# A change to a kernel

A Trainium2 kernel in raw Bass. Each change is traced through the code before it is run; then its result is given, and at the end why.

## The inputs

From the reference program:

~~~python
kernel_name = 'mk_cond_resid_d2_seqx_r8_5cfb20'
~~~

The reference program's inputs, by name, type and shape:

~~~text
x: float32 [32, 32, 256]
itok_B_0_7: int32 [32]
L0_cond_weights: float32 [8, 32, 32]
L1_cond_Wg: float32 [256, 1024]
L1_cond_Wu: float32 [256, 1024]
L1_cond_Wd: float32 [1024, 256]
L1_cond_Ag: float32 [8, 256, 16]
L1_cond_Bg: float32 [8, 16, 1024]
L1_cond_Au: float32 [8, 256, 16]
L1_cond_Bu: float32 [8, 16, 1024]
L1_cond_Ad: float32 [8, 1024, 16]
L1_cond_Bd: float32 [8, 16, 256]
~~~

## The kernel

This version passes the check below.

~~~python
from contextlib import ExitStack
import concourse.bass as bass
from concourse import mybir
F32 = mybir.dt.float32
F32R = mybir.dt.float32r
I32 = mybir.dt.int32
ALU = mybir.AluOpType
ACT = mybir.ActivationFunctionType
AX = mybir.AxisListType
ENG = mybir.EngineType
def cond_resid_kernel(nc, x, idx, w0, Wg, Wu, Wd, A_in, B_all, A_down, out):
    S, C, D = x.shape
    N, R2, BW = B_all.shape
    R = R2 // 2
    I = Wg.shape[1]
    P = 128
    SG = P // C
    G = S // SG
    K = D // P
    CH = 512
    NC = I // CH
    T = CH // P
    KK = NC * T
    Q = G * NC
    LR = SG * R
    WX = 2 * LR + D
    WARM = 9
    assert 2 * LR == P and SG * C == P and 2 * R == C and BW == 2 * I + D
    with ExitStack() as ctx:
        def sb(name, shape, dt=F32):
            return ctx.enter_context(nc.sbuf_tensor(name, shape, dt))
        def sem(name):
            return ctx.enter_context(nc.semaphore(name))
        def bank(name):
            return ctx.enter_context(nc.psum_tensor(name, [P, 512], F32))
        idx_i = sb("idx_i", [P, S], I32)
        idx_f = sb("idx_f", [P, G, SG])
        own = sb("own", [P, 2 * SG])
        idx_own = sb("idx_own", [P, G])
        n_row = sb("n_row", [P, N])
        act_warm = sb("act_warm", [P, 1])
        onehot = sb("onehot", [P, G, N])
        idx_sel = sb("idx_sel", [P, G, SG])
        ident = sb("ident", [P, P])
        w0_rep = sb("w0_rep", [P, C, N])
        w0_prod = sb("w0_prod", [P, 2, C, N])
        w0_own = sb("w0_own", [P, G, C])
        pe_warm = sb("pe_warm", [P, P])
        w0_diag = sb("w0_diag", [P, G, SG, C])
        x_sb = sb("x_sb", [P, G, D])
        x1 = sb("x1", [P, G, K, P])
        xT = sb("xT", [P, G, 4, P])
        xs_hi = sb("xs_hi", [P, 2, 4, P], F32R)
        xs_lo = sb("xs_lo", [P, 2, 4, P], F32R)
        a_raw = sb("a_raw", [P, 2, N, K, R])
        a_grp = sb("a_grp", [P, 2, K, 2, SG, R])
        xa = sb("xa", [P, 2, 2, SG, 2, R])
        w_raw = sb("w_raw", [P, NC, 2, K, CH])
        w_hi = sb("w_hi", [P, 2, K, I], F32R)
        w_lo = sb("w_lo", [P, 2, K, I], F32R)
        row = sb("row", [P, 1], I32)
        row_bit = sb("row_bit", [P, 1], I32)
        is_lo = sb("is_lo", [P, 1])
        sign_lo = sb("sign_lo", [P, 1])
        b_raw = sb("b_raw", [P, 2, 2 * I])
        bd_raw = sb("bd_raw", [P, 2, D])
        b_grp = sb("b_grp", [P, 2, 2 * I], F32R)
        bd_grp = sb("bd_grp", [P, 2, D], F32R)
        ad_raw = sb("ad_raw", [P, N, KK, R])
        ad_grp = sb("ad_grp", [P, 2, KK, SG, R])
        wd_raw = sb("wd_raw", [P, NC, T, D])
        wdx = sb("wdx", [P, 2, KK, WX], F32R)
        sg = sb("sg", [P, 2, CH])
        h = sb("h", [P, 2, T, P])
        hT_hi = sb("hT_hi", [P, 2, T, P], F32R)
        hT_lo = sb("hT_lo", [P, 2, T, P], F32R)
        xd = sb("xd", [P, SG, 2, R])
        xd_hi = sb("xd_hi", [P, P], F32R)
        xd_lo = sb("xd_lo", [P, P], F32R)
        out_sb = sb("out_sb", [P, 2, D])
        gate_ps = [bank(f"gate_ps{i}") for i in range(2)]
        up_ps = [bank(f"up_ps{i}") for i in range(2)]
        y_ps = [bank(f"y_ps{i}") for i in range(2)]
        hT_ps = bank("hT_ps")
        side_ps = bank("side_ps")
        def l0_at(g):
            return (gate_ps[g] if g < 2 else side_ps)[:, 0:D]
        def x1T_at(g):
            return (up_ps[g] if g < 2 else side_ps)[:, D:D + K * P]
        def a_at(g):
            return (y_ps[g] if g < 2 else side_ps)[:, 0:2 * LR]
        def xaT_at(g):
            return (hT_ps, y_ps[1], side_ps)[min(g, 2)][:, D:D + 2 * P]
        idx_in = sem("idx_in")
        w0_in = sem("w0_in")
        x_in = [sem(f"x_in{i}") for i in range(G // 2)]
        a_in = sem("a_in")
        wg_in = [sem(f"wg_in{c}") for c in range(NC)]
        wu_in = [sem(f"wu_in{c}") for c in range(NC)]
        ad_in = sem("ad_in")
        wd_in = [sem(f"wd_in{c}") for c in range(NC)]
        b_raw_in = [[sem(f"b_raw_in{i}_{c}") for c in range(NC)] for i in range(2)]
        bd_raw_in = [sem(f"bd_raw_in{i}") for i in range(2)]
        b_hi_ready = sem("b_hi_ready")
        b_ready = sem("b_ready")
        bd_hi_ready = sem("bd_hi_ready")
        bd_grp_ready = sem("bd_grp_ready")
        row_ready = sem("row_ready")
        consts_ready = sem("consts_ready")
        out_sent = [sem(f"out_sent{i}") for i in range(2)]
        dve_step = sem("dve_step")
        ident_step = sem("ident_step")
        ident_ready = sem("ident_ready")
        n_row_ready = sem("n_row_ready")
        warm_ready = sem("warm_ready")
        w0_own_ready = sem("w0_own_ready")
        diag_ready = sem("diag_ready")
        l0_done = sem("l0_done")
        x1_ready = sem("x1_ready")
        x1T_done = sem("x1T_done")
        x1T_ready = sem("x1T_ready")
        a_grp_ready = sem("a_grp_ready")
        a_done = sem("a_done")
        xa_ready = sem("xa_ready")
        xaT_done = sem("xaT_done")
        xaT_ready = sem("xaT_ready")
        split_hi = sem("split_hi")
        split_lo = sem("split_lo")
        xs_hi_ready = sem("xs_hi_ready")
        xs_lo_ready = sem("xs_lo_ready")
        x1_hi_ready = sem("x1_hi_ready")
        x1_lo_ready = sem("x1_lo_ready")
        ad_grp_ready = sem("ad_grp_ready")
        ad_hi_ready = sem("ad_hi_ready")
        ad_lo_ready = sem("ad_lo_ready")
        gate_done = sem("gate_done")
        up_done = sem("up_done")
        silu_ready = sem("silu_ready")
        h_ready = sem("h_ready")
        hT_done = sem("hT_done")
        hT_hi_ready = sem("hT_hi_ready")
        hT_lo_ready = sem("hT_lo_ready")
        down_done = sem("down_done")
        xd_ready = sem("xd_ready")
        xdT_done = sem("xdT_done")
        xd_hi_ready = sem("xd_hi_ready")
        xd_lo_ready = sem("xd_lo_ready")
        y_done = sem("y_done")
        out_ready = sem("out_ready")
        def w_chunk(mat, c, arrived):
            cols = slice(c * CH, (c + 1) * CH)
            return (w_raw[:, c, mat], w_hi[:, mat, :, cols], w_lo[:, mat, :, cols], (arrived, 16))
        def b_part(tile, c):
            return tile.rearrange("p (m i) -> p m i", m=2)[:, :, c * CH:(c + 1) * CH]
        WD = slice(LR, LR + D)
        OWN = [(0, 1), (1, 2), (2, 3), (3, 4), (4, 6), (6, 8)]
        splits = [
            w_chunk(0, 0, wg_in[0]),
            w_chunk(1, 0, wu_in[0]),
            w_chunk(0, 1, wg_in[1]),
            w_chunk(1, 1, wu_in[1]),
            (wd_raw[:, 0], wdx[:, 0, 0:T, WD], wdx[:, 1, 0:T, WD], (wd_in[0], 16)),
            (wd_raw[:, 1], wdx[:, 0, T:KK, WD], wdx[:, 1, T:KK, WD], (wd_in[1], 16)),
        ]
        W_SPLIT, WD_SPLIT = {(0, 0): 1, (1, 0): 2, (0, 1): 3, (1, 1): 4}, (5, 6)
        def by_tile(ap):
            return ap.rearrange("q (p k) -> q k p", k=K)
        def ad_cols(g):
            return slice(0, LR) if g % 2 == 0 else slice(LR + D, WX)
        def rank_cols(g):
            return slice(0, LR) if g % 2 == 0 else slice(D, D + LR)
        def out_cols(g):
            return slice(LR, LR + D) if g % 2 == 0 else slice(0, D)
        tok = x.rearrange("(g s) c d -> (s c) g d", g=G)
        out_tok = out.rearrange("(g s) c d -> g (s c) d", g=G)
        block = ctx.enter_context(nc.Block())
        def load_x(eng, i):
            eng.dma_start(x_sb[:, 2 * i:2 * i + 2], tok[:, 2 * i:2 * i + 2]).then_inc(x_in[i], 16)
        def load_w(eng, c):
            for m, (W, arrived) in enumerate(((Wg, wg_in), (Wu, wu_in))):
                eng.dma_start(w_raw[:, c, m], W.rearrange("(p k) i -> p k i", k=K)[:, :, c * CH:(c + 1) * CH]
                              ).then_inc(arrived[c], 16)
        @block.sync
        def _(sp):
            sp.dma_start(idx_i[:], idx.partition_broadcast(P)).then_inc(idx_in, 16)
            load_x(sp, 0)
            load_w(sp, 0)
            sp.wait_ge(idx_in, 16)
            def samples(g):
                _, ns = nc.values_load_multi_w_load_instructions(
                    idx_i[0:1, SG * g:SG * (g + 1)], engines=[ENG.SP], min_val=0, max_val=N - 1,
                    skip_runtime_bounds_check_because="adapter indices are 0..N-1")
                return ns
            def gather_b(g, c, ns):
                if g >= 2:
                    sp.wait_ge(b_ready, NC * (g - 2) + c + 1)
                for s in range(SG):
                    rows = b_part(B_all[bass.ds(ns[s], 1), :, 0:2 * I].rearrange("a r i -> (a r) i"), c)
                    sp.dma_start(b_part(b_raw[s * C:(s + 1) * C, g % 2], c), rows).then_inc(b_raw_in[g % 2][c], 16)
            def gather_bd(g, ns):
                if g >= 2:
                    sp.wait_ge(bd_grp_ready, g - 1)
                for s in range(SG):
                    rows = B_all[bass.ds(ns[s], 1), :, 2 * I:BW].rearrange("a r i -> (a r) i")
                    sp.dma_start(bd_raw[s * C:(s + 1) * C, g % 2], rows).then_inc(bd_raw_in[g % 2], 16)
            def load_wd(c):
                sp.dma_start(wd_raw[:, c].rearrange("p t d -> p (t d)"),
                             Wd.rearrange("(c p t) d -> c p (t d)", c=NC, t=T)[c]).then_inc(wd_in[c], 16)
            def store(g):
                sp.wait_ge(out_ready, g + 1)
                sp.dma_start(out_tok[g], out_sb[:, g % 2]).then_inc(out_sent[g % 2], 16)
            ns = samples(0)
            gather_b(0, 0, ns)
            load_x(sp, 1)
            load_w(sp, 1)
            gather_b(0, 1, ns)
            sp.dma_start(ad_raw[:], A_down).then_inc(ad_in, 16)
            load_wd(0)
            gather_bd(0, ns)
            ns = samples(1)
            gather_b(1, 0, ns)
            load_wd(1)
            gather_b(1, 1, ns)
            gather_bd(1, ns)
            for i in range(2, G // 2):
                load_x(sp, i)
            for g in range(G):
                if g + 2 < G:
                    ns = samples(g + 2)
                    for c in range(NC):
                        gather_b(g + 2, c, ns)
                    gather_bd(g + 2, ns)
                if g >= 2:
                    store(g - 2)
            store(G - 2)
            store(G - 1)
            for b in range(2):
                sp.wait_ge(out_sent[b], 16 * (G // 2))
        @block.gpsimd
        def _(pool):
            pool.memset(ident[:], 0.0).then_inc(ident_step, 1)
            pool.wait_ge(ident_step, 1)
            pool.affine_select(out=ident[:], in_=ident[:], compare_op=ALU.not_equal, fill=1.0, base=0,
                               pattern=[[-1, P]], channel_multiplier=1).then_inc(ident_ready, 1)
            pool.iota(row[:], pattern=[[0, 1]], base=0, channel_multiplier=1).then_inc(row_ready, 1)
            pool.wait_ge(idx_in, 16)
            pool.wait_ge(a_in, 16)
            def adapters(g):
                _, ns = nc.values_load_multi_w_load_instructions(
                    idx_i[0:1, SG * g:SG * (g + 1)], engines=[ENG.Pool], min_val=0, max_val=N - 1,
                    skip_runtime_bounds_check_because="adapter indices are 0..N-1")
                return ns
            def gather_a(g):
                ns = adapters(g)
                if g >= 2:
                    pool.wait_ge(a_done, g - 1)
                for s in range(SG):
                    last = pool.tensor_copy(
                        a_grp[:, g % 2, :, :, s, :],
                        a_raw[:, :, bass.ds(ns[s], 1), :, :].rearrange("p m a k r -> p k (m a) r"))
                last.then_inc(a_grp_ready, 1)
            def gather_ad(g):
                ns = adapters(g)
                if g == 0:
                    pool.wait_ge(ad_in, 16)
                if g >= 2:
                    pool.wait_ge(ad_lo_ready, g - 1)
                for s in range(SG):
                    last = pool.tensor_copy(
                        ad_grp[:, g % 2, :, s, :],
                        ad_raw[:, bass.ds(ns[s], 1)].rearrange("p a t r -> p (a t) r"))
                last.then_inc(ad_grp_ready, 1)
            gather_a(0)
            gather_a(1)
            gather_a(2)
            for g in range(G):
                gather_ad(g)
                if g + 3 < G:
                    gather_a(g + 3)
        @block.scalar
        def _(act):
            act.dma_start(w0_rep[:], w0).then_inc(w0_in, 16)
            act.dma_start(a_raw[:], A_in).then_inc(a_in, 16)
            act.wait_ge(n_row_ready, 1)
            act.activation(act_warm[:], n_row[:, 0:1], ACT.Silu)
            def x1T_out(g):
                act.wait_ge(x1T_done, g + 1)
                act.activation(xT[:, g, 0:K], x1T_at(g).rearrange("p (k t) -> p k t", k=K),
                               ACT.Copy).then_inc(x1T_ready, 1)
            def xaT_out(g):
                act.wait_ge(xaT_done, g + 1)
                act.activation(xT[:, g, K:K + 2], xaT_at(g).rearrange("p (m t) -> p m t", m=2),
                               ACT.Copy).then_inc(xaT_ready, 1)
            def weight_hi(i):
                raw, hi, _, (arrived, count) = splits[i]
                act.wait_ge(arrived, count)
                act.activation(hi, raw, ACT.Copy).then_inc(split_hi, 1)
            def x1_hi_first():
                act.wait_ge(x1T_ready, 1)
                act.activation(xs_hi[:, 0, 0:K], xT[:, 0, 0:K], ACT.Copy).then_inc(x1_hi_ready, 1)
            def group_hi(g):
                act.wait_ge(x1T_ready, g + 1)
                act.wait_ge(xaT_ready, g + 1)
                if g >= 2:
                    act.wait_ge(up_done, NC * (g - 1))
                k = slice(K, K + 2) if g == 0 else slice(0, K + 2)
                act.activation(xs_hi[:, g % 2, k], xT[:, g, k], ACT.Copy).then_inc(xs_hi_ready, 1)
            def b_hi(g, c):
                act.wait_ge(b_raw_in[g % 2][c], 16 * SG * (g // 2 + 1))
                if g == 0:
                    act.wait_ge(consts_ready, 2)
                if g >= 2:
                    act.wait_ge(up_done, NC * (g - 2) + c + 1)
                act.activation(b_part(b_grp[:, g % 2], c), b_part(b_raw[:, g % 2], c), ACT.Copy, scale=sign_lo[:]
                               ).then_inc(b_hi_ready, 1)
            def ad_hi(g):
                act.wait_ge(ad_grp_ready, g + 1)
                if g >= 2:
                    act.wait_ge(down_done, NC * (g - 1))
                act.activation(wdx[:, 0, :, ad_cols(g)], ad_grp[:, g % 2].rearrange("p t s r -> p t (s r)"),
                               ACT.Copy).then_inc(ad_hi_ready, 1)
            def bd_hi(g):
                act.wait_ge(bd_raw_in[g % 2], 16 * SG * (g // 2 + 1))
                if g >= 2:
                    act.wait_ge(y_done, g - 1)
                act.activation(bd_grp[:, g % 2], bd_raw[:, g % 2], ACT.Copy, scale=sign_lo[:]).then_inc(bd_hi_ready, 1)
            def silu(q):
                act.wait_ge(gate_done, q + 1)
                if q >= 2:
                    act.wait_ge(h_ready, q - 1)
                act.activation(sg[:, q % 2], gate_ps[q % 2][:], ACT.Silu).then_inc(silu_ready, 1)
            def hidden_hi(q):
                act.wait_ge(hT_done, q + 1)
                if q >= 2:
                    act.wait_ge(down_done, q - 1)
                act.activation(hT_hi[:, q % 2], hT_ps[:].rearrange("p (t n) -> p t n", t=T),
                               ACT.Copy).then_inc(hT_hi_ready, 1)
            def rank_hi(g):
                act.wait_ge(xdT_done, g + 1)
                if g + 3 < G:
                    act.wait_ge(xaT_done, g + 4)
                if g >= 1:
                    act.wait_ge(y_done, g)
                act.activation(xd_hi[:], side_ps[:, 0:P], ACT.Copy).then_inc(xd_hi_ready, 1)
            x1T_out(0)
            x1_hi_first()
            weight_hi(0)
            x1T_out(1)
            weight_hi(1)
            xaT_out(0)
            group_hi(0)
            b_hi(0, 0)
            xaT_out(1)
            group_hi(1)
            weight_hi(2)
            x1T_out(2)
            silu(0)
            weight_hi(3)
            hidden_hi(0)
            b_hi(0, 1)
            xaT_out(2)
            silu(1)
            weight_hi(4)
            ad_hi(0)
            b_hi(1, 0)
            weight_hi(5)
            for q in range(2, Q + 1):
                g, c = q // NC, q % NC
                if q < Q:
                    silu(q)
                hidden_hi(q - 1)
                if q == 2:
                    b_hi(1, 1)
                    bd_hi(0)
                    bd_hi(1)
                    ad_hi(1)
                if c == 0 and g + 1 < G:
                    group_hi(g + 1)
                if c == 1:
                    rank_hi(g - 1)
                if c == 1 and g + 2 < G:
                    xaT_out(g + 2)
                if q < Q and g + 1 < G:
                    b_hi(g + 1, c)
                if c == 1 and g + 1 < G:
                    ad_hi(g + 1)
                    bd_hi(g + 1)
                if c == 0 and g + 2 < G:
                    x1T_out(g + 2)
            rank_hi(G - 1)
        @block.tensor
        def _(pe):
            def l0(g):
                batch = [first for first, _ in OWN]
                if g in batch:
                    pe.wait_ge(diag_ready, batch.index(g) + 1)
                if g % 2 == 0:
                    pe.wait_ge(x_in[g // 2], 16)
                if g >= 3:
                    pe.wait_ge(xaT_ready, g)
                if g >= 4:
                    pe.wait_ge(xd_lo_ready, g - 3)
                pe.matmul(l0_at(g), w0_diag[:, g].rearrange("p s c -> p (s c)"), x_sb[:, g],
                          start=True, stop=True).then_inc(l0_done, 1)
            def x1_turn(g):
                if g == 0:
                    pe.wait_ge(ident_ready, 1)
                pe.wait_ge(x1_ready, g + 1)
                for k in range(K):
                    mm = pe.transpose(x1T_at(g)[:, k * P:(k + 1) * P], x1[:, g, k], ident[:])
                mm.then_inc(x1T_done, 1)
            def rank_in(g):
                pe.wait_ge(x1T_ready, g + 1)
                pe.wait_ge(a_grp_ready, g + 1)
                for k in range(K):
                    mm = pe.matmul(a_at(g), xT[:, g, k],
                                   a_grp[:, g % 2, k].rearrange("p m s r -> p (m s r)"),
                                   start=(k == 0), stop=(k == K - 1))
                mm.then_inc(a_done, 1)
            def xa_turn(g):
                pe.wait_ge(xa_ready, g + 1)
                for m in range(2):
                    mm = pe.transpose(xaT_at(g)[:, m * P:(m + 1) * P],
                                      xa[:, g % 2, m].rearrange("p s l r -> p (s l r)"), ident[:])
                mm.then_inc(xaT_done, 1)
            def mlp_hi(q, mat, ps):
                g, c = q // NC, q % NC
                cols = slice(c * CH, (c + 1) * CH)
                if g == 0:
                    pe.wait_ge(split_hi, W_SPLIT[mat, c])
                for k in range(K):
                    for x_part in (xs_hi, xs_lo):
                        pe.matmul(ps, x_part[:, g % 2, k], w_hi[:, mat, k, cols],
                                  start=(k == 0 and x_part is xs_hi), stop=False)
            def mlp_lo(q, mat, ps):
                g, c = q // NC, q % NC
                cols = slice(c * CH, (c + 1) * CH)
                if g == 0:
                    pe.wait_ge(split_lo, W_SPLIT[mat, c])
                for k in range(K):
                    pe.matmul(ps, xs_hi[:, g % 2, k], w_lo[:, mat, k, cols], start=False, stop=False)
            def lora_part(q, mat, ps, done):
                g, c = q // NC, q % NC
                b = g % 2
                if mat == 0:
                    pe.wait_ge(b_ready, q + 1)
                rows = b_part(b_grp[:, b], c)[:, mat]
                pe.matmul(ps, xs_hi[:, b, K + mat], rows, start=False, stop=False)
                pe.matmul(ps, xs_lo[:, b, K + mat], rows, start=False, stop=True).then_inc(done, 1)
            def mlp_gate(q):
                g, c = q // NC, q % NC
                if g >= 1 and c == 0:
                    pe.wait_ge(xs_hi_ready, g + 1)
                    pe.wait_ge(xs_lo_ready, g + 1)
                if q >= 2:
                    pe.wait_ge(silu_ready, q - 1)
                mlp_hi(q, 0, gate_ps[q % 2][:])
                mlp_lo(q, 0, gate_ps[q % 2][:])
            def mlp_up(q):
                if q >= 2:
                    pe.wait_ge(h_ready, q - 1)
                mlp_hi(q, 1, up_ps[q % 2][:])
                mlp_lo(q, 1, up_ps[q % 2][:])
            def lora_gate(q):
                lora_part(q, 0, gate_ps[q % 2][:], gate_done)
            def lora_up(q):
                lora_part(q, 1, up_ps[q % 2][:], up_done)
            def hidden_turn(q):
                pe.wait_ge(h_ready, q + 1)
                if q == 0:
                    pe.wait_ge(xaT_ready, 1)
                else:
                    pe.wait_ge(hT_hi_ready, q)
                    pe.wait_ge(hT_lo_ready, q)
                for t in range(T):
                    mm = pe.transpose(hT_ps[:, t * P:(t + 1) * P], h[:, q % 2, t], ident[:])
                mm.then_inc(hT_done, 1)
            def down(q):
                g, c = q // NC, q % NC
                if c == 0:
                    pe.wait_ge(ad_lo_ready, g + 1)
                    if g >= 2:
                        pe.wait_ge(out_ready, g - 1)
                if g == 0:
                    pe.wait_ge(split_hi, WD_SPLIT[c])
                    pe.wait_ge(split_lo, WD_SPLIT[c])
                pe.wait_ge(hT_hi_ready, q + 1)
                pe.wait_ge(hT_lo_ready, q + 1)
                at = 0 if g % 2 == 0 else LR
                ps = y_ps[g % 2][:, 0:LR + D]
                for t in range(T):
                    kk = c * T + t
                    hi, lo = (wdx[:, l, kk, at:at + LR + D] for l in range(2))
                    pe.matmul(ps, hT_hi[:, q % 2, t], hi, start=(kk == 0), stop=False)
                    pe.matmul(ps, hT_hi[:, q % 2, t], lo, start=False, stop=False)
                    mm = pe.matmul(ps, hT_lo[:, q % 2, t], hi, start=False, stop=(kk == KK - 1))
                mm.then_inc(down_done, 1)
            def rank_turn(g):
                pe.wait_ge(xd_ready, g + 1)
                if g >= 1:
                    pe.wait_ge(xd_lo_ready, g)
                if g + 3 < G:
                    pe.wait_ge(xa_ready, g + 4)
                pe.transpose(side_ps[:, 0:P], xd[:].rearrange("p s l r -> p (s l r)"), ident[:]).then_inc(xdT_done, 1)
            def rank_out(g):
                pe.wait_ge(bd_grp_ready, g + 1)
                pe.wait_ge(xd_hi_ready, g + 1)
                pe.wait_ge(xd_lo_ready, g + 1)
                ps = y_ps[g % 2][:, out_cols(g)]
                pe.matmul(ps, xd_hi[:], bd_grp[:, g % 2], start=False, stop=False, skip_group_check=True)
                pe.matmul(ps, xd_lo[:], bd_grp[:, g % 2], start=False, stop=True,
                          skip_group_check=True).then_inc(y_done, 1)
            pe.wait_ge(warm_ready, 1)
            for _ in range(WARM):
                pe.matmul(side_ps[:, 0:P], pe_warm[:], pe_warm[:], start=True, stop=True)
            l0(0)
            x1_turn(0)
            l0(1)
            rank_in(0)
            x1_turn(1)
            pe.wait_ge(x1_hi_ready, 1)
            pe.wait_ge(x1_lo_ready, 1)
            mlp_hi(0, 0, gate_ps[0][:])
            xa_turn(0)
            rank_in(1)
            mlp_lo(0, 0, gate_ps[0][:])
            mlp_up(0)
            xa_turn(1)
            l0(2)
            pe.wait_ge(xs_hi_ready, 1)
            pe.wait_ge(xs_lo_ready, 1)
            lora_gate(0)
            lora_up(0)
            x1_turn(2)
            mlp_gate(1)
            rank_in(2)
            mlp_up(1)
            hidden_turn(0)
            lora_gate(1)
            xa_turn(2)
            lora_up(1)
            mlp_gate(2)
            mlp_up(2)
            l0(3)
            down(0)
            lora_gate(2)
            hidden_turn(1)
            lora_up(2)
            x1_turn(3)
            down(1)
            rank_in(3)
            for q in range(3, Q + 1):
                g, c = q // NC, q % NC
                n = g + 2
                if q < Q:
                    mlp_gate(q)
                    lora_gate(q)
                hidden_turn(q - 1)
                if c == 0 and n < G:
                    l0(n)
                if c == 1:
                    rank_turn(g - 1)
                if c == 1 and n < G:
                    xa_turn(n)
                if q < Q:
                    mlp_up(q)
                    lora_up(q)
                if c == 0 and n < G:
                    x1_turn(n)
                if c == 1:
                    rank_out(g - 1)
                down(q - 1)
                if c == 0 and n < G:
                    rank_in(n)
            rank_turn(G - 1)
            rank_out(G - 1)
        @block.vector
        def _(dve):
            steps = 0
            def chain(ins):
                nonlocal steps
                steps += 1
                ins.then_inc(dve_step, 1)
                dve.wait_ge(dve_step, steps)
            dve.memset(pe_warm[:], 0.0).then_inc(warm_ready, 1)
            for n in range(N):
                last = dve.memset(n_row[:, n:n + 1], float(n))
            last.then_inc(n_row_ready, 1)
            chain(dve.memset(own[:], 0.0))
            for s in range(SG):
                last = dve.memset(own[s * C:(s + 1) * C, s:2 * SG:SG], 1.0)
            chain(last)
            dve.wait_ge(row_ready, 1)
            chain(dve.tensor_scalar(row_bit[:], row[:], R, None, ALU.bitwise_and))
            dve.tensor_scalar(is_lo[:], row_bit[:], 1.0 / R, None, ALU.mult).then_inc(consts_ready, 1)
            dve.tensor_scalar(sign_lo[:], row_bit[:], -2.0 / R, 1.0, ALU.mult, ALU.add).then_inc(consts_ready, 1)
            dve.wait_ge(idx_in, 16)
            chain(dve.tensor_copy(idx_f[:].rearrange("p g s -> p (g s)"), idx_i[:]))
            own_g = own[:, 0:SG].unsqueeze(1).to_broadcast([P, G, SG])
            chain(dve.tensor_tensor(idx_sel[:], idx_f[:], own_g, ALU.mult))
            chain(dve.tensor_reduce(idx_own[:], idx_sel[:], AX.X, ALU.add))
            chain(dve.tensor_tensor(onehot[:], idx_own[:].unsqueeze(2).to_broadcast([P, G, N]),
                                    n_row[:].unsqueeze(1).to_broadcast([P, G, N]), ALU.is_equal))
            dve.wait_ge(w0_in, 16)
            def own_products(i):
                first, end = OWN[i]
                if i >= 1:
                    dve.wait_ge(w0_own_ready, i)
                for g in range(first, end):
                    last = dve.tensor_tensor(
                        w0_prod[:, g - first], w0_rep[:],
                        onehot[:, g].unsqueeze(1).to_broadcast([P, C, N]), ALU.mult)
                chain(last)
            def own_sums(i):
                first, end = OWN[i]
                gs = slice(first, end)
                dve.tensor_reduce(w0_own[:, gs], w0_prod[:, 0:end - first], AX.X, ALU.add).then_inc(w0_own_ready, 1)
                dve.wait_ge(w0_own_ready, i + 1)
                shape = [P, end - first, SG, C]
                dve.tensor_tensor(w0_diag[:, gs], w0_own[:, gs].unsqueeze(2).to_broadcast(shape),
                                  own[:, 0:SG].unsqueeze(1).unsqueeze(3).to_broadcast(shape),
                                  ALU.mult).then_inc(diag_ready, 1)
            def own_weights(i):
                own_products(i)
                own_sums(i)
            def x1_add(g):
                dve.wait_ge(l0_done, g + 1)
                dve.tensor_tensor(x1[:, g], by_tile(l0_at(g)), by_tile(x_sb[:, g]),
                                  ALU.add).then_inc(x1_ready, 1)
            def xa_place(g):
                dve.wait_ge(a_done, g + 1)
                if g >= 2:
                    dve.wait_ge(xaT_done, g - 1)
                dve.tensor_tensor(
                    xa[:, g % 2].rearrange("p m s l r -> p (m s) l r"),
                    a_at(g).rearrange("p (j r) -> p j r", r=R).unsqueeze(2)
                    .to_broadcast([P, 2 * SG, 2, R]),
                    own[:].unsqueeze(2).unsqueeze(3).to_broadcast([P, 2 * SG, 2, R]), ALU.mult).then_inc(xa_ready, 1)
            def weight_lo(i):
                raw, hi, lo, _ = splits[i]
                dve.wait_ge(split_hi, i + 1)
                dve.tensor_tensor(lo, raw, hi.bitcast(F32), ALU.subtract).then_inc(split_lo, 1)
            def b_lo(g, c):
                dve.wait_ge(b_hi_ready, NC * g + c + 1)
                rows = b_part(b_grp[:, g % 2], c)
                dve.scalar_tensor_tensor(out=rows, in0=b_part(b_raw[:, g % 2], c), scalar=is_lo[:],
                                         in1=rows.bitcast(F32), op0=ALU.mult, op1=ALU.add).then_inc(b_ready, 1)
            def ad_lo(g):
                dve.wait_ge(ad_hi_ready, g + 1)
                dve.tensor_tensor(wdx[:, 1, :, ad_cols(g)], ad_grp[:, g % 2].rearrange("p t s r -> p t (s r)"),
                                  wdx[:, 0, :, ad_cols(g)].bitcast(F32), ALU.subtract).then_inc(ad_lo_ready, 1)
            def bd_lo(g):
                dve.wait_ge(bd_hi_ready, g + 1)
                dve.scalar_tensor_tensor(out=bd_grp[:, g % 2], in0=bd_raw[:, g % 2], scalar=is_lo[:],
                                         in1=bd_grp[:, g % 2].bitcast(F32), op0=ALU.mult, op1=ALU.add
                                         ).then_inc(bd_grp_ready, 1)
            def x1_lo_first():
                dve.wait_ge(x1_hi_ready, 1)
                dve.tensor_tensor(xs_lo[:, 0, 0:K], xT[:, 0, 0:K], xs_hi[:, 0, 0:K].bitcast(F32),
                                  ALU.subtract).then_inc(x1_lo_ready, 1)
            def group_lo(g):
                dve.wait_ge(xs_hi_ready, g + 1)
                k = slice(K, K + 2) if g == 0 else slice(0, K + 2)
                dve.tensor_tensor(xs_lo[:, g % 2, k], xT[:, g, k], xs_hi[:, g % 2, k].bitcast(F32),
                                  ALU.subtract).then_inc(xs_lo_ready, 1)
            def hidden_lo(q):
                dve.wait_ge(hT_hi_ready, q + 1)
                dve.tensor_tensor(hT_lo[:, q % 2], hT_ps[:].rearrange("p (t n) -> p t n", t=T),
                                  hT_hi[:, q % 2].bitcast(F32), ALU.subtract).then_inc(hT_lo_ready, 1)
            def hidden(q):
                dve.wait_ge(silu_ready, q + 1)
                dve.wait_ge(up_done, q + 1)
                if q >= 2:
                    dve.wait_ge(hT_done, q - 1)
                dve.tensor_tensor(h[:, q % 2], up_ps[q % 2][:].rearrange("n (p t) -> n t p", t=T),
                                  sg[:, q % 2].rearrange("n (p t) -> n t p", t=T), ALU.mult).then_inc(h_ready, 1)
            def rank_place(g):
                dve.wait_ge(down_done, NC * (g + 1))
                if g >= 1:
                    dve.wait_ge(xdT_done, g)
                dve.tensor_tensor(
                    xd[:], y_ps[g % 2][:, rank_cols(g)].rearrange("p (s r) -> p s r", s=SG).unsqueeze(2)
                    .to_broadcast([P, SG, 2, R]),
                    own[:, 0:SG].unsqueeze(2).unsqueeze(3).to_broadcast([P, SG, 2, R]), ALU.mult).then_inc(xd_ready, 1)
            def rank_lo(g):
                dve.wait_ge(xd_hi_ready, g + 1)
                if g + 3 < G:
                    dve.wait_ge(xaT_ready, g + 4)
                dve.tensor_tensor(xd_lo[:], side_ps[:, 0:P], xd_hi[:].bitcast(F32), ALU.subtract).then_inc(xd_lo_ready, 1)
            def final(g):
                dve.wait_ge(y_done, g + 1)
                if g >= 2:
                    dve.wait_ge(out_sent[g % 2], 16 * (g // 2))
                dve.tensor_tensor(by_tile(out_sb[:, g % 2]), by_tile(y_ps[g % 2][:, out_cols(g)]), x1[:, g],
                                  ALU.add).then_inc(out_ready, 1)
            own_weights(0)
            own_products(1)
            x1_add(0)
            own_sums(1)
            x1_lo_first()
            x1_add(1)
            own_weights(2)
            xa_place(0)
            weight_lo(0)
            xa_place(1)
            weight_lo(1)
            group_lo(0)
            b_lo(0, 0)
            x1_add(2)
            group_lo(1)
            weight_lo(2)
            hidden(0)
            weight_lo(3)
            hidden_lo(0)
            b_lo(0, 1)
            xa_place(2)
            own_weights(3)
            hidden(1)
            weight_lo(4)
            ad_lo(0)
            b_lo(1, 0)
            weight_lo(5)
            for q in range(2, Q + 1):
                g, c = q // NC, q % NC
                n = g + 2
                if c == 1:
                    rank_place(g - 1)
                if c == 0 and n < G:
                    x1_add(n)
                hidden_lo(q - 1)
                if c == 1:
                    rank_lo(g - 1)
                if q < Q:
                    hidden(q)
                if q == 2:
                    b_lo(1, 1)
                    bd_lo(0)
                    bd_lo(1)
                    ad_lo(1)
                if c == 1:
                    final(g - 1)
                if c == 0 and g + 1 < G:
                    group_lo(g + 1)
                if q < Q and g + 1 < G:
                    b_lo(g + 1, c)
                if c == 0 and g in (1, 3):
                    own_weights((g + 7) // 2)
                if c == 1 and g + 1 < G:
                    ad_lo(g + 1)
                    bd_lo(g + 1)
                if c == 0 and n < G:
                    xa_place(n)
            rank_place(G - 1)
            rank_lo(G - 1)
            final(G - 1)
def kernel(x, itok_B_0_7, L0_cond_weights, L1_cond_Wg, L1_cond_Wu, L1_cond_Wd, L1_cond_Ag, L1_cond_Bg,
           L1_cond_Au, L1_cond_Bu, L1_cond_Ad, L1_cond_Bd):
    import numpy as _np
    import concourse.bacc as _bacc
    from concourse import mybir as _mybir
    from concourse.bass_utils import run_bass_kernel_spmd as _run
    P, T = 128, 4
    N, D, R = L1_cond_Ag.shape
    I = L1_cond_Ad.shape[1]
    a_in = _np.stack([L1_cond_Ag, L1_cond_Au]).reshape(2, N, P, D // P, R).transpose(2, 0, 1, 3, 4)
    a_down = _np.reshape(L1_cond_Ad, (N, I // (P * T), P, T, R)).transpose(2, 0, 1, 3, 4).reshape(P, N, I // P, R)
    w0 = _np.transpose(L0_cond_weights, (1, 2, 0))
    C = w0.shape[0]
    b_all = _np.concatenate([L1_cond_Bg, L1_cond_Bu, L1_cond_Bd], axis=2)
    data = {
        "x": x, "idx": itok_B_0_7, "w0": _np.concatenate([w0] * (P // C)),
        "Wg": L1_cond_Wg, "Wu": L1_cond_Wu, "Wd": L1_cond_Wd, "A_in": a_in,
        "B_all": _np.concatenate([b_all, b_all], axis=1), "A_down": a_down,
    }
    nc = _bacc.Bacc("TRN2", target_bir_lowering=False, num_devices=1)
    arrays, args = {}, []
    for name, a in data.items():
        a = _np.ascontiguousarray(a)
        arrays[f"in_{name}"] = a
        args.append(nc.dram_tensor(f"in_{name}", a.shape, _mybir.dt.from_np(a.dtype), kind="ExternalInput").ap())
    args.append(nc.dram_tensor("out_dram", x.shape, _mybir.dt.float32, kind="ExternalOutput").ap())
    cond_resid_kernel(nc, *args)
    r = _run(nc, [arrays], core_ids=[0])
    return r.results[0]["out_dram"]
~~~

## The check

Each version is built for the chip and then run in the instruction-level simulator with its race detector on. The run must end, and the outputs must be finite and agree with the reference within bounds. A version can fail by a data race, a semaphore race, a deadlock, NaN or inf, wrong values, a read of memory that it has not written, or a refusal by the build. The simulator fills memory that was never written with NaN and refuses most reads of bytes that still belong to an earlier tile.

## Change 1, to the kernel above

~~~diff
--- before.py
+++ after.py
@@ -43,7 +43,7 @@
         idx_sel = sb("idx_sel", [P, G, SG])
         ident = sb("ident", [P, P])
         w0_rep = sb("w0_rep", [P, C, N])
-        w0_prod = sb("w0_prod", [P, 2, C, N])
+        w0_prod = sb("w0_prod", [P, C, N])
         w0_own = sb("w0_own", [P, G, C])
         pe_warm = sb("pe_warm", [P, P])
         w0_diag = sb("w0_diag", [P, G, SG, C])
@@ -113,6 +113,7 @@
         ident_ready = sem("ident_ready")
         n_row_ready = sem("n_row_ready")
         warm_ready = sem("warm_ready")
+        w0_prod_ready = sem("w0_prod_ready")
         w0_own_ready = sem("w0_own_ready")
         diag_ready = sem("diag_ready")
         l0_done = sem("l0_done")
@@ -153,7 +154,6 @@
         def b_part(tile, c):
             return tile.rearrange("p (m i) -> p m i", m=2)[:, :, c * CH:(c + 1) * CH]
         WD = slice(LR, LR + D)
-        OWN = [(0, 1), (1, 2), (2, 3), (3, 4), (4, 6), (6, 8)]
         splits = [
             w_chunk(0, 0, wg_in[0]),
             w_chunk(1, 0, wu_in[0]),
@@ -356,8 +356,8 @@
             x1T_out(2)
             silu(0)
             weight_hi(3)
+            b_hi(0, 1)
             hidden_hi(0)
-            b_hi(0, 1)
             xaT_out(2)
             silu(1)
             weight_hi(4)
@@ -369,31 +369,35 @@
                 if q < Q:
                     silu(q)
                 hidden_hi(q - 1)
-                if q == 2:
-                    b_hi(1, 1)
-                    bd_hi(0)
-                    bd_hi(1)
-                    ad_hi(1)
-                if c == 0 and g + 1 < G:
-                    group_hi(g + 1)
                 if c == 1:
                     rank_hi(g - 1)
                 if c == 1 and g + 2 < G:
                     xaT_out(g + 2)
-                if q < Q and g + 1 < G:
-                    b_hi(g + 1, c)
+                if q == 2:
+                    x1T_out(3)
+                    b_hi(1, 1)
+                    ad_hi(1)
+                    bd_hi(0)
+                if q == 3:
+                    group_hi(2)
+                if q == 4:
+                    b_hi(2, 1)
+                    bd_hi(1)
+                if q >= 4 and c == 0 and g + 1 < G:
+                    group_hi(g + 1)
+                if 3 <= q < Q and g + 1 < G:
+                    at = q + 2 if q > 3 else 4
+                    b_hi(at // NC, at % NC)
                 if c == 1 and g + 1 < G:
                     ad_hi(g + 1)
                     bd_hi(g + 1)
-                if c == 0 and g + 2 < G:
+                if q >= 4 and c == 0 and g + 2 < G:
                     x1T_out(g + 2)
             rank_hi(G - 1)
         @block.tensor
         def _(pe):
             def l0(g):
-                batch = [first for first, _ in OWN]
-                if g in batch:
-                    pe.wait_ge(diag_ready, batch.index(g) + 1)
+                pe.wait_ge(diag_ready, g + 1)
                 if g % 2 == 0:
                     pe.wait_ge(x_in[g // 2], 16)
                 if g >= 3:
@@ -510,10 +514,13 @@
                 pe.matmul(ps, xd_hi[:], bd_grp[:, g % 2], start=False, stop=False, skip_group_check=True)
                 pe.matmul(ps, xd_lo[:], bd_grp[:, g % 2], start=False, stop=True,
                           skip_group_check=True).then_inc(y_done, 1)
+            def keep_warm(times):
+                for _ in range(times):
+                    pe.matmul(side_ps[:, 0:P], pe_warm[:], pe_warm[:], start=True, stop=True)
             pe.wait_ge(warm_ready, 1)
-            for _ in range(WARM):
-                pe.matmul(side_ps[:, 0:P], pe_warm[:], pe_warm[:], start=True, stop=True)
+            keep_warm(WARM)
             l0(0)
+            keep_warm(2)
             x1_turn(0)
             l0(1)
             rank_in(0)
@@ -602,27 +609,20 @@
             chain(dve.tensor_tensor(onehot[:], idx_own[:].unsqueeze(2).to_broadcast([P, G, N]),
                                     n_row[:].unsqueeze(1).to_broadcast([P, G, N]), ALU.is_equal))
             dve.wait_ge(w0_in, 16)
-            def own_products(i):
-                first, end = OWN[i]
-                if i >= 1:
-                    dve.wait_ge(w0_own_ready, i)
-                for g in range(first, end):
-                    last = dve.tensor_tensor(
-                        w0_prod[:, g - first], w0_rep[:],
-                        onehot[:, g].unsqueeze(1).to_broadcast([P, C, N]), ALU.mult)
-                chain(last)
-            def own_sums(i):
-                first, end = OWN[i]
-                gs = slice(first, end)
-                dve.tensor_reduce(w0_own[:, gs], w0_prod[:, 0:end - first], AX.X, ALU.add).then_inc(w0_own_ready, 1)
-                dve.wait_ge(w0_own_ready, i + 1)
-                shape = [P, end - first, SG, C]
-                dve.tensor_tensor(w0_diag[:, gs], w0_own[:, gs].unsqueeze(2).to_broadcast(shape),
-                                  own[:, 0:SG].unsqueeze(1).unsqueeze(3).to_broadcast(shape),
-                                  ALU.mult).then_inc(diag_ready, 1)
-            def own_weights(i):
-                own_products(i)
-                own_sums(i)
+            def own_products(g):
+                if g >= 1:
+                    dve.wait_ge(w0_own_ready, g)
+                dve.tensor_tensor(w0_prod[:], w0_rep[:], onehot[:, g].unsqueeze(1).to_broadcast([P, C, N]),
+                                  ALU.mult).then_inc(w0_prod_ready, 1)
+            def own_sums(g):
+                dve.wait_ge(w0_prod_ready, g + 1)
+                dve.tensor_reduce(w0_own[:, g], w0_prod[:], AX.X, ALU.add).then_inc(w0_own_ready, 1)
+                dve.wait_ge(w0_own_ready, g + 1)
+                dve.tensor_tensor(w0_diag[:, g], w0_own[:, g].unsqueeze(1).to_broadcast([P, SG, C]),
+                                  own[:, 0:SG].unsqueeze(2).to_broadcast([P, SG, C]), ALU.mult).then_inc(diag_ready, 1)
+            def own_weights(g):
+                own_products(g)
+                own_sums(g)
             def x1_add(g):
                 dve.wait_ge(l0_done, g + 1)
                 dve.tensor_tensor(x1[:, g], by_tile(l0_at(g)), by_tile(x_sb[:, g]),
@@ -710,10 +710,10 @@
             group_lo(1)
             weight_lo(2)
             hidden(0)
+            xa_place(2)
             weight_lo(3)
+            b_lo(0, 1)
             hidden_lo(0)
-            b_lo(0, 1)
-            xa_place(2)
             own_weights(3)
             hidden(1)
             weight_lo(4)
@@ -732,19 +732,25 @@
                     rank_lo(g - 1)
                 if q < Q:
                     hidden(q)
+                if c == 1:
+                    final(g - 1)
                 if q == 2:
                     b_lo(1, 1)
+                    ad_lo(1)
                     bd_lo(0)
+                if q == 3:
+                    group_lo(2)
+                    own_weights(4)
+                if q == 4:
+                    b_lo(2, 1)
                     bd_lo(1)
-                    ad_lo(1)
-                if c == 1:
-                    final(g - 1)
-                if c == 0 and g + 1 < G:
+                if q >= 4 and c == 0 and g + 1 < G:
                     group_lo(g + 1)
-                if q < Q and g + 1 < G:
-                    b_lo(g + 1, c)
-                if c == 0 and g in (1, 3):
-                    own_weights((g + 7) // 2)
+                if 3 <= q < Q and g + 1 < G:
+                    at = q + 2 if q > 3 else 4
+                    b_lo(at // NC, at % NC)
+                if c == 0 and 5 <= g + 3 < G:
+                    own_weights(g + 3)
                 if c == 1 and g + 1 < G:
                     ad_lo(g + 1)
                     bd_lo(g + 1)
~~~

### Trace

**Step 1. The diff in order.**
- `w0_prod` shrinks to `[P, C, N]`; semaphore `w0_prod_ready` is added; `OWN` is removed.
- ACT, before the loop: `b_hi(0, 1)` moves ahead of `hidden_hi(0)`.
- ACT loop: `x1T_out(3)`, `b_hi(1, 1)`, `ad_hi(1)` and `bd_hi(0)` at q=2; `group_hi(2)` at q=3; `b_hi(2, 1)` and `bd_hi(1)` at q=4; later `b_hi` calls use `at`. Touches `xT`, `xs_hi`, `b_grp`, `wdx`, `bd_grp` and their counts.
- PE: `l0` waits `diag_ready` g+1; `keep_warm(2)` follows `l0(0)`, writing `side_ps`.
- DVE: `own_*` become per group; `xa_place(2)` and `b_lo(0, 1)` move up.
- DVE loop: mirrors ACT, with `final` earlier, `bd_lo(1)` at q=4 and `own_weights(4)` at q=3.

**Step 2. Sizes.** `xT` holds `K + 2` = 4 tiles in use, so K=2 and D=256. `2 * LR == P` gives LR=64; with `SG * C == P` and `2 * R == C`, SG·R=64. The old `OWN` ended at 8, so G=8. The two-entry `WD_SPLIT` gives NC=2, so Q=16, T=4 and KK=8. SG stays symbolic: one gather adds 16·SG to its semaphore.

**Step 3. Per-group w0 weights.** `own_products(g)` waits `w0_own_ready` g before overwriting the single `w0_prod`, and `own_sums(g)` waits `w0_prod_ready` g+1 before reading. The reduce takes [P, C, N] to [P, C], and the diagonal multiply broadcasts both operands to [P, SG, C]. `onehot` came through `chain`. Calls are 0, 1, 2, 3, then 4 at q=3, and 5, 6, 7 at q=4, 6, 8. `l0(4)` is at PE q=4 and needs `diag_ready` 5, supplied at DVE q=3; `l0(5)` at q=6 needs 6, supplied at q=4. The last, `l0(7)` at q=10, needs 8, supplied at q=8. This part holds.

**Step 4. `keep_warm(2)`.** Does it hit a live bank? It writes `side_ps[:, 0:P]`, whereas `l0(0)` uses `gate_ps[0]`. The first other user of `side_ps` is `l0(2)`, later on PE with `start=True`. The Trainium skill's PSUM page states that matmuls start and complete in program order, so `l0(2)` lands last.

**Step 5. `b_hi` and `b_lo` order.** Counts must come in the order (g,c). Before the loop: (0,0), (0,1), (1,0). q=2: (1,1). q=3: `at`=4, (2,0). q=4: (2,1), then `at`=6, (3,0). q=5: (3,1). q=13: `at`=15, (7,1). DVE has the same list. `b_hi` for index q+2 waits `up_done` q-1, which PE has produced by its iteration q-1. Order and supply both agree.

**Step 6. `x1T_out(3)`, `group_hi(2)` and `xa_place(2)`.** At ACT q=2 `x1T_out(3)` waits `x1T_done` 4 from `x1_turn(3)`, which sits before PE's loop. Ahead of it `lora_gate(2)` needs `b_ready` 3 from the pre-loop `b_lo(1, 0)`, and its own `x1_ready` 4 comes from `x1_add(3)` at the head of DVE q=2. Neither depends on ACT's later q=2 work. `group_hi(2)` at q=3 needs `xaT_ready` 3 and `up_done` 2; `mlp_gate(4)` is the first reader on PE and waits counts 3. `xa_place(2)` needs `a_done` 3; `rank_in(2)` follows `mlp_gate(1)`, which needs `split_lo` 3 from the earlier `weight_lo(2)`. No cycle here.

**Step 7. `bd_hi` order on ACT.** q=2 issues `bd_hi(0)`. At q=3, g=1 and c=1, so `if c == 1 and g + 1 < G` issues `bd_hi(2)`. Only q=4 issues `bd_hi(1)`. Then q=5 gives `bd_hi(3)`. The order is therefore 0, 2, 1, 3. DVE likewise: `bd_lo(0)` at q=2, `bd_lo(2)` at q=3, `bd_lo(1)` at q=4. The semaphores count calls in group order, so meanings shift.

**Step 8. Does this deadlock?** `bd_lo(2)` waits `bd_hi_ready` 3, and the third increment is `bd_hi(1)` in ACT q=4. DVE stands still in q=3 until then. ACT needs on the way:
- `bd_hi(2)`: `y_done` 1. `rank_out(0)` is in PE q=3 and has `bd_grp_ready` 1 from `bd_lo(0)`. Its data needs `gather_bd(2)`, also released by 1.
- `silu(4)`: `gate_done` 5. `lora_gate(4)` needs `b_ready` 5, given by `b_lo(2, 0)`, earlier in DVE q=3; `mlp_gate(4)` needs `xs_lo_ready` 3 from `group_lo(2)`, also earlier.
- `hidden_hi(3)`: `hT_done` 4. `hidden_turn(3)` needs `h_ready` 4 from `hidden(3)`, and `hT_lo_ready` 3 from `hidden_lo(2)`, both earlier in DVE q=3.
- `b_hi(2, 1)`: `up_done` 2, and a gather released by `b_ready` 2.

ACT reaches `bd_hi(1)`, and DVE resumes. No hang.

**Step 9. What count 2 of `bd_grp_ready` releases.** `bd_lo(2)` now makes it 2. SP's `gather_bd(3)` waits `sp.wait_ge(bd_grp_ready, g - 1)`, that is 2, then DMAs into `bd_raw[..., 1]`. That count formerly meant that `bd_lo(1)` had finished with `bd_raw[:, 1]`. Now `bd_lo(1)`, whose `in0=bd_raw[:, g % 2]` is that slot, is in DVE q=4, after `x1_add(4)`, `hidden_lo(3)`, `hidden(4)` and `b_lo(2, 1)`.

Could another wait hold SP back? Before `gather_bd(3)` it passes only `gather_b(3, 0)` and `gather_b(3, 1)`, on `b_ready` 3 and 4, both given by DVE q=2. Its first `store` comes an iteration later. Nothing puts the read before the DMA write, or the write after it. `bd_hi(1)` alone is safe, since `bd_lo(2)` waited for it.

**Step 10. Consequence and the other reader.** If the DMA lands first, `bd_lo(1)` combines group 1's `bd_hi` result with group 3's raw rows, so the values would be wrong too. `rank_out(1)` at PE q=5 waits `bd_grp_ready` 2, already met by `bd_lo(2)`; it also waits `xd_lo_ready` 2 from `rank_lo(1)` in DVE q=5, behind `bd_lo(1)` in a queue the skill describes as strict FIFO. That wait covers `bd_lo(1)` as well, so this is no fault.

**Step 11. Remaining places.** `ad_hi` and `ad_lo` keep the order 0, 1, 2, 3. `final(0)`, moved earlier, needs `y_done` 1, which `bd_lo(0)` at q=2 already permits.

**Step 12. Forecast.** The q=4 placement of `bd_hi(1)` and `bd_lo(1)` behind group 2's calls lets `gather_bd(3)` overwrite `bd_raw[:, 1]` with no order against `bd_lo(1)`'s read. It exists on every schedule, and wrong values are only its consequence. A data race is expected first.

Verdict before the run: it fails with a data race (chance of passing: 4 in 100).

### Result

The version failed with a data race.

~~~text
RaceCondition: Single-core race (core 0)
WRITE(bd_raw) without proper synchronization with prior op READ(bd_raw) which is DVE instruction #79, but this WRITE is only synchronized with DVE instructions through #74. The current op is SDMA packets on HWDGE queue of SP (qSPDynamicHW) engines 0,1,2,3,4,5,6,7,8,9,10,11,12,13,14,15 (#56 on engine 0).
Prior Instruction I-2589 : DVE TensorScalarPtr wait:S[bd_hi_ready]>=2 out=[dt.float32r@bd_grp_set+256:[[512, 128], [1, 256]]] in=[dt.float32@bd_raw_set+256:[[512, 128], [1, 256]], dt.float32@is_lo_set:[[1, 128], [1, 1]], dt.float32@bd_grp_set+256:[[512, 128], [1, 256]]] op0=AluOpType.mult reverse0=False op1=AluOpType.add reverse1=False apply_transpose=False is_tensor_scalar_addr=False is_scalar_tensor_tensor=True is_tensor_tensor_scan=False negate_second_output=False  update:S[bd_grp_ready]++1
Current Instruction I-331 :  SP DMACopy out=[dt.float32@bd_raw_set+256:[[512, 32], [1, 256]], R64[SP_bcreg0_lo:SP_bcreg0_hi]] in=[dt.float32@in_B_all_set:R[SP_tmp_329][[2304, 32], [1, 256]], R64[SP_bcreg0_lo:SP_bcreg0_hi]] queue=qSPDynamicHW mode=Copy oob_is_err=True cce_op=AluOpType.bypass single_packet=False ant_dge_precooked=True  update:S[bd_raw_in1]+=16
~~~

## Trying a fix

Step 9 found this race. DVE #79, waiting `bd_hi_ready` 2, is `bd_lo(1)` reading `bd_raw` at +256, slot 1. The write `bd_raw_in1` is `gather_bd(3)`, released through #74, `bd_lo(2)`, five calls earlier. Group 1 must precede group 2 on ACT and DVE.

~~~diff
--- before.py
+++ after.py
@@ -381,7 +381,7 @@
                 if q == 3:
                     group_hi(2)
+                    bd_hi(1)
                 if q == 4:
                     b_hi(2, 1)
-                    bd_hi(1)
                 if q >= 4 and c == 0 and g + 1 < G:
                     group_hi(g + 1)
@@ -742,7 +742,7 @@
                     group_lo(2)
                     own_weights(4)
+                    bd_lo(1)
                 if q == 4:
                     b_lo(2, 1)
-                    bd_lo(1)
                 if q >= 4 and c == 0 and g + 1 < G:
                     group_lo(g + 1)
~~~

Both engines now run groups 0, 1, 2, 3, so `bd_grp_ready` 2 follows `bd_lo(1)` and protects `gather_bd(3)` as well as `rank_out(1)`. `bd_hi(1)` needs only the gather issued before SP's loop, so the q=3 placement adds no cycle. No buffer or increment is added. The remaining risk is a second fault in the other moved calls; their counts appear to agree, so a pass is expected. Chance of passing: 91 in 100.

The patched version passed the check.

The pass confirms that the order 0, 1, 2, 3 cures the race and brings no hang or wrong value in the simulator; the patched version was not run on a chip. It adds no wait. It gives up only the placement of `bd_hi(1)` and `bd_lo(1)` at q=4; the other moves stay. The ACT and DVE hunks were tested only together. The printed code shows no other place to mend.

## Why change 1 failed

The rule that decides is in the code's counts: a count says how many calls have finished, and names a group only while the calls run in group order. In the first kernel `bd_lo(0)` and `bd_lo(1)` both ran at q=2, ahead of group 2's call, which protected the slot. A chip could be harmed: the Trainium skill's architecture page calls unsynchronised access to the same memory a real hazard (not run).

The trace in hindsight. Step 7 found the shifted order, and step 9 turned it into the reported pair; the order and the pair recount correctly.

Step 9 has two slips. The first is "Before `gather_bd(3)` it passes only `gather_b(3, 0)` and `gather_b(3, 1)`". SP's loop also passes `gather_b(2, 0)`, `gather_b(2, 1)` and `gather_bd(2)`, on `b_ready` 1 and 2 and `bd_grp_ready` 1. None of these orders the read. The second is "both given by DVE q=2": `b_ready` 3 comes from `b_lo(1, 0)` before the loop, as step 6 says, and only 4 comes from `b_lo(1, 1)` at q=2. Neither changes the verdict.

The failing run has DVE reaching `bd_lo(1)`, so step 8's no-hang finding stands up to there. Step 10's matter, `rank_out(1)`'s wait for `bd_grp_ready` 2 met by `bd_lo(2)`, was not reported: its wait for `xd_lo_ready` 2 covers `bd_lo(1)`; in the patched version count 2 is raised by `bd_lo(1)`.

To carry over. When a change reorders calls that increment one counting semaphore, list the calls in their new issue order and check, for each wait on that count, that every call it must cover is among the calls that the count has included when the wait passes, or is ordered in some other way. Check the waits on other engines too, such as a DMA refill of a double-buffered slot.
